# A change to a kernel

A Trainium2 kernel in raw Bass. Each change is traced through the code before it is run; then its result is given, and at the end why.

## The inputs

From the reference program:

~~~python
kernel_name = 'mk_metaformer_d2_conv_nhwc512_r4_d81c88'
~~~

The reference program's inputs, by name, type and shape:

~~~text
x: float32 [4, 32, 32, 128]
L0_conv_qkv_w: float32 [384, 128]
L0_conv_qkv_b: float32 [384]
L0_conv_proj_w: float32 [128, 128]
L0_conv_proj_b: float32 [128]
L0_ffn_router_w: float32 [128, 8]
L0_ffn_w1: float32 [8, 128, 256]
L0_ffn_w2: float32 [8, 256, 128]
L0_ffn_w3: float32 [8, 128, 256]
L1_conv_gamma: float32 [1, 1, 1, 128]
L1_conv_beta: float32 [1, 1, 1, 128]
L1_ffn_router_w: float32 [128, 8]
L1_ffn_router_b: float32 [8]
L1_ffn_w1: float32 [8, 128, 256]
L1_ffn_b1: float32 [8, 256]
L1_ffn_wg: float32 [8, 256, 256]
L1_ffn_bg: float32 [8, 256]
L1_ffn_wv: float32 [8, 256, 256]
L1_ffn_bv: float32 [8, 256]
L1_ffn_w2: float32 [8, 256, 128]
L1_ffn_b2: float32 [8, 128]
~~~

## The kernel

This version passes the check below. Parts that the changes do not touch are left out, as marked.

~~~python
import numpy as np
import concourse.bass as bass
from concourse import mybir
from contextlib import ExitStack
F32 = mybir.dt.float32
F32R = mybir.dt.float32r
BF16 = mybir.dt.bfloat16
I32, U32, U16 = mybir.dt.int32, mybir.dt.uint32, mybir.dt.uint16
ALU = mybir.AluOpType
ACT = mybir.ActivationFunctionType
AXIS_X = mybir.AxisListType.X
P = 128
TOKENS = 4 * 32 * 32
TILES = TOKENS // P
BLOCK = 512
BLOCKS = TOKENS // BLOCK
BT = BLOCK // P
WIN = 64
BW = BLOCK // WIN
HEADS, HD = 16, 8
HP = HEADS // 2
E, FF = 8, 256
FT = FF // P
UNITS = E * FT
GROUPS, MEMBERS = 4, 32
ATT_EPS, TOK_EPS, WHITEN_EPS = 1e-6, 1e-5, 1e-7
NEWTON_STEPS = 3
def constants():
    ch = np.arange(P)
    d = ch % HD
    head = ch // HD
    half = HD // 2
    inv = 1.0 / 10000.0 ** (2 * ((d % half) // 2) / half)
    n = np.arange(WIN)
    place = np.where(d[:, None] < half, n[None, :] // 8, n[None, :] % 8)
    ang = place * inv[:, None]
    cos, sin = np.cos(ang), np.sin(ang) * np.where(d % 2, 1.0, -1.0)[:, None]
    scale = HD ** -0.5
    e = np.arange(E)
    return {
        "ident": np.eye(P),
        "rope": np.concatenate([cos * scale, sin * scale, cos, sin], 1),
        "in_quad": (head[:, None] % 4 == np.arange(4)[None, :]),
        "block_mean": np.full((P, P), 1.0 / BLOCK),
        "same_group": (ch[:, None] // MEMBERS == ch[None, :] // MEMBERS),
        "minus_half": np.full((P, BT), -0.5),
        "first_wins": np.broadcast_to(E - e[None, :], (P, E)),
        "region": np.broadcast_to(REGION * e[None, :], (P, E)),
        "region_end": REGION * e[None, :] + ch[:, None],
        "up_to": np.broadcast_to((e[None, :] <= e[:, None]).reshape(1, E * E), (P, E * E)),
        "slot_no": np.broadcast_to(np.repeat(np.arange(GROUP_MAX), E + 1)[None, :], (P, GROUP_MAX * (E + 1))),
    }
def half_constants():
    one = np.uint16(0x3F80)
    return np.concatenate([np.eye(P), np.triu(np.ones((P, P)), 1), np.ones((P, P))], 1).astype(np.uint16) * one
REGION = TOKENS + P
REGION_ROWS = E * REGION + P
PAIRS = 2 * TOKENS
ROW, GATE_AT, PLACE_AT = 130, 128, 129
OUT_OF_RANGE = 1 << 20
FILL = 16
FILLS = -(-REGION_ROWS // (P * FILL))
UNIT = 8
MOE_GROUPS = (8, 16, 16, 31)
GROUP_AT = tuple(sum(MOE_GROUPS[:g]) for g in range(len(MOE_GROUPS)))
GROUP_MAX = max(MOE_GROUPS)
TILES_MOE = sum(MOE_GROUPS)
REGS = 8
RING = 16
YRING = 4
FLIGHTS = 8
CONST_AT, CONST_WIDTH = {}, 0
for _name, _table in constants().items():
    CONST_AT[_name] = (CONST_WIDTH, _table.shape[1])
    CONST_WIDTH += _table.shape[1]
SMALL_AT, SMALL_WIDTH = {}, 0
for _name, _width in (("qk_bias", 4), ("v_bias", P), ("proj_bias", P), ("router0", E), ("router1", E),
                      ("router1_bias", E), ("gamma", P), ("beta", P), ("b1", UNITS)):
    SMALL_AT[_name] = (SMALL_WIDTH, _width)
    SMALL_WIDTH += _width
PIECES = BLOCKS * BT
BLOCK_STEP = {"a_stats": -8, "a_y": -7, "T": -6, "Q": -5, "Q_turn": -4, "K": -4, "K_turn": -3, "Q0": -3, "Kb0": -2,
              "Q1": -1, "Kb1": -1, "V0": 0, "Vm0": 1, "V1": 2, "Vm1": 3, "J": 7, "J_add": 7, "stats1": 7, "rows": 8, "turn": 9}
UNIT_STEP = {"logits": 10, "route": 11, "gates": 11, "place": 12, "list": 13}
PIECE_STEP = {"S": -1, "max": 0, "sub": 0, "exp": 0, "sum": 1, "norm": 1, "PT": 2, "O": 3}
PUT_STEP = 12
SPLIT_STEP = tuple(3 * e - 6 for e in range(E))
TILE0 = PIECES + 1
FOLD_AT, FOLD_GAP = TILE0 + 28, 5
RAW_AT = 35
WARM_PIECE, WARM_BLOCK, WARM_CHAIN = 8, 6, 3
COV_STEP = {"sum0": 0, "c_stats": 0, "yc": 1, "yturn": 2, "mean": 2, "cov": 3}
HEAD1 = {0: 0, 1: 1, 2: 2, 3: 3, 4: 8, 5: 10, 6: 16, 7: 18}
ROUTE1 = (3, 5, 16, 24)
TILE1 = 8
PUT1 = {0: (4,) * 16, 1: tuple(8 + n // 2 for n in range(16)), 2: tuple(19 + n // 2 for n in range(16)),
        3: tuple(27 + n for n in range(16))}
ORDER = ("up", "Vm0", "Vm1", "O", "S", "J", "V0", "V1", "dn", "out", "xt", "ht",
         "a_y", "Kb0", "Kb1", "rows", "route", "white", "max", "sub", "J_add", "stats1", "a_stats", "Q_turn", "K_turn", "sum", "exp",
         "Q0", "Q1", "norm", "yc", "sum0", "T", "turn", "logits", "gates", "place", "list", "put",
         "PT", "Q", "K", "split", "fold_w", "fold", "c_stats", "yturn", "mean", "cov")
def tile_steps(layer, at):
    for t in range(TILES_MOE):
        T = layer * TILES_MOE + t
        if t % 2 == 0:
            yield at[t] - 1, "xt", layer * PAIRS_MOE + t // 2
        yield at[t], "up", T
        yield at[t] + 1, "ht", T
        yield at[t] + 2, "dn", T
        yield at[t] + 2, "out", T
def first_layer():
    for n in range(BLOCKS):
        for name, s in BLOCK_STEP.items():
            yield BT * n + s, name, n
    for p in range(PIECES):
        for name, s in PIECE_STEP.items():
            yield p + s, name, p
    for u in range(len(MOE_GROUPS)):
        last = BT * (2 * u + 1)
        for name, s in UNIT_STEP.items():
            yield last + s, name, 2 * u + 1 if name == "logits" else u
        for j in range(UNIT):
            for k in range(2):
                yield last + PUT_STEP + (2 * j + k if u == 3 else j), "put", (u * UNIT + j) * 2 + k
    for e in range(E):
        yield SPLIT_STEP[e], "split", e
        yield FOLD_AT + FOLD_GAP * e - 2, "fold_w", e
        yield FOLD_AT + FOLD_GAP * e, "fold", e
    yield from tile_steps(0, [TILE0 + t for t in range(TILES_MOE)])
def between():
    for i in range(BLOCKS):
        for name, s in COV_STEP.items():
            yield i + s, name, i
def second_layer():
    for i in range(BLOCKS):
        b, s, gap = BLOCKS + i, HEAD1[i], 1 if i >= 4 else 0
        yield s, "white", i
        yield s + gap + 0.1, "stats1", b
        yield s + 2 * gap + 0.2, "rows", b
        yield s + 1 + 3 * gap, "turn", b
        if b % 2:
            yield s + 1 + 4 * gap, "logits", b
    for u in range(len(MOE_GROUPS)):
        U, s = len(MOE_GROUPS) + u, ROUTE1[u]
        yield s, "route", U
        yield s, "gates", U
        yield s + (u > 0), "place", U
        yield s + (u > 0), "list", U
        for n in range(2 * UNIT):
            yield PUT1[u][n], "put", U * 2 * UNIT + n
    yield from tile_steps(1, [TILE1 + t for t in range(TILES_MOE)])
def in_order(steps):
    return [(name, i) for _, _, i, name in sorted((s, ORDER.index(name), i, name) for s, name, i in steps)]
PAIRS_MOE = (TILES_MOE + 1) // 2
LAYER0, MIDDLE, LAYER1 = in_order(first_layer()), in_order(between()), in_order(second_layer())
PAIRED = {"S": (0, 4), "PT": (6,), "Q": (6,), "K": (6,)}
COV_BANKS, UP_BANKS, WHITE_BANKS = (4, 5, 6, 7), (0, 7), (6, 4)
BANK = {"T": 2, "V0": 3, "V1": 3, "turn": 3, "O": 2, "J": 3, "logits": 2, "place": 2, "xt": 1, "ht": 5, "dn": 4, "fold": 6}
TURNS = {**PAIRED, "up": UP_BANKS, "white": WHITE_BANKS, "yturn": COV_BANKS, "mean": COV_BANKS, "cov": COV_BANKS}
SIDE, NEWTON0, NEWTON1 = 3, 6, 7
def bank_fills():
    table, needs, filled, turn, pair_end, single_end = {}, {}, [0] * 8, {}, [0] * 8, [0] * 8
    for name, i in LAYER0 + MIDDLE + LAYER1:
        if name in TURNS:
            banks = TURNS[name]
            b = banks[turn.get(banks, 0) % len(banks)]
            turn[banks] = turn.get(banks, 0) + 1
        elif name in BANK:
            b = BANK[name]
        else:
            continue
        needs[name, i] = [(b, filled[b])] if filled[b] else []
        table[name, i] = (b, filled[b])
        filled[b] += 1
        if name in PAIRED:
            pair_end[b + 1] = filled[b]
            if single_end[b + 1]:
                needs[name, i].append((b + 1, single_end[b + 1]))
                single_end[b + 1] = 0
        elif b % 2:
            single_end[b] = filled[b]
            if pair_end[b]:
                needs[name, i].append((b - 1, pair_end[b]))
                pair_end[b] = 0
    return table, needs
FILL_OF, NEEDS = bank_fills()
def build(nc, x, const, halves, small, att_w, proj_w, w13, w2_0, w1gv, w2_1, gv_bias, b2, place, out):
    ctx = ExitStack()
    with ctx:
        def sb(name, shape, dt=F32):
            return ctx.enter_context(nc.sbuf_tensor(name, shape, dt))
        def sem(name):
            return ctx.enter_context(nc.semaphore(name))
        def after(engine, semaphore, count):
            if count > 0:
                engine.wait_ge(semaphore, count)
        X = sb("X", [P, TILES, P])
        C = sb("C", [P, CONST_WIDTH])
        S = sb("S", [P, SMALL_WIDTH])
        qkv_w = sb("qkv_w", [P, 5, P])
        wo = sb("wo", [P, P])
        half = sb("half", [P, 3 * P], U16)
        before_b = half[:, P:2 * P].bitcast(BF16)
        ones_b = half[:, 2 * P:3 * P].bitcast(BF16)
        att_bias = sb("att_bias", [P, P])
        Wh = [sb(f"Wh{l}", [P, E, 2 * FF], F32R) for l in range(2)]
        Wl = [sb(f"Wl{l}", [P, E, 2 * FF], F32R) for l in range(2)]
        W2 = [sb(f"W2_{l}", [P, UNITS, P]) for l in range(2)]
        b1_share = sb("b1_share", [P, UNITS])
        w1_mean = sb("w1_mean", [P, 2, FT])
        place_c = sb("place_c", [P, 2 * TILES], U32)
        pad = sb("pad", [P, ROW])
        rows_a = sb("rows_a", [P, UNIT, 2, ROW])
        rowbuf = sb("rowbuf", [P, RING, ROW])
        xh, xl = (sb(n, [P, 2, 2 * P], F32R) for n in ("xh", "xl"))
        work = sb("work", [P, 6, BLOCK])
        yT = work[:, 0:2, :]
        sg, hh, hT = (work[:, k, :].rearrange("p (s n) -> p s n", s=2) for k in (2, 3, 4))
        raw0 = work[:, 2:4, :]
        ysb = work[:, 5, :].rearrange("p (b n) -> p b n", n=P)
        RAW = FT * (P + 2 * FF)
        spare = sb("spare", [P, UNIT * 2 * ROW])
        rows_c = spare[:, :].rearrange("p (j k n) -> p j k n", j=UNIT, k=2)
        raw1, gv_row = spare[:, 0:RAW], spare[0:E, RAW:RAW + 2 * FF]
        b2buf = spare[:, 0:RING * P].rearrange("p (b n) -> p b n", n=P)
        means = sb("means", [P, P])
        cov_acc = sb("cov_acc", [P, P])
        smax, ssum, srec = (sb(n, [P, BT, HEADS]) for n in ("smax", "ssum", "srec"))
        stats = {n: sb(f"stats_{n}", [P, BT, 6]) for n in "amc"}
        mv = {n: sb(f"mv_{n}", [P, 2, BT, 2]) for n in "amc"}
        var, rstd, nmr = ({n: sb(f"{w}_{n}", [P, 2, BT]) for n in "amc"} for w in ("var", "rstd", "nmr"))
        diag, trace, rtrace, rstrace = (sb(n, [P, 1]) for n in ("diag", "trace", "rtrace", "rstrace"))
        minus_mean = sb("minus_mean", [P, 1])
        lg1, lg2, won, prefix_q = (sb(n, [P, UNIT, E]) for n in ("lg1", "lg2", "won", "prefix_q"))
        top1, top2, first1, first2, esum, erec = (sb(n, [P, UNIT]) for n in (
            "top1", "top2", "first1", "first2", "esum", "erec"))
        expo = sb("expo", [P, UNIT, E + 1])
        chosen = sb("chosen", [P, UNIT, 2, E])
        picked = sb("picked", [P, UNIT, 2, E])
        member = sb("member", [P, UNIT + 1, E], BF16)
        where_f = sb("where_f", [P, UNIT, 2])
        where = sb("where", [P, 2, 2 * UNIT], U32)
        ends = sb("ends", [P, E], U32)
        count = sb("count", [P, 2, 2, E])
        base_e = sb("base_e", [P, E])
        part = sb("part", [1, E, E])
        full_t, left_t, cum_t, quota = (sb(n, [1, E]) for n in ("full_t", "left_t", "cum_t", "quota"))
        done_t = sb("done_t", [1, 2, 2, E])
        cum0 = sb("cum0", [1, E + 1])
        base9 = sb("base9", [1, E + 1])
        passed = sb("passed", [1, GROUP_MAX, E + 2])
        hit, row9 = (sb(n, [1, GROUP_MAX, E + 1]) for n in ("hit", "row9"))
        row_f, exp_f = sb("row_f", [1, GROUP_MAX]), sb("exp_f", [1, GROUP_MAX])
        todo = sb("todo", [1, 2 * len(MOE_GROUPS), 2, 32], I32)
        with ExitStack() as attention:
            def asb(name, shape):
                return attention.enter_context(nc.sbuf_tensor(name, shape, F32))
            ya = asb("ya", [P, BT, P])
            yaT = [work[:, k, :] for k in (4, 5)]
            Q = asb("Q", [P, BLOCK])
            Kbd = asb("Kbd", [P, BW, 4, WIN])
            On = asb("On", [P, BLOCK])
            Sx = asb("Sx", [P, 3, HEADS * WIN])
            tq, tk = asb("tq", [P, 2, BLOCK]), asb("tk", [P, 2, BLOCK])
            kr = tk[:, 0, :]
            PT = asb("PT", [P, HP, P])
            Vm = asb("Vm", [P, BW, 4, HP * HD])
        fetched = sb("fetched", [P, 4, BT, 2 * P])
        rows_b = sb("rows_b", [P, UNIT, 2, ROW])
        yc = sb("yc", [P, 2, BT, P])
        matrices = sb("matrices", [P, 8, P])
        mean_c, cov, covd, sig, N1, tmpn = (matrices[:, k, :] for k in range(6))
        Pm = matrices[:, 6:8, :]
        N2, whiten = covd, cov
        brow = sb("brow", [P, P])
        def features(i):
            return Wh[0][:, i, :].bitcast(F32)
        def on(n):
            return On if n % 2 else spare[:, 0:BLOCK]
        def sx(p):
            k = p % BT
            return Sx[:, k, :] if k < 3 else spare[:, UNIT * ROW:UNIT * ROW + HEADS * WIN]
        def con(name):
            a, w = CONST_AT[name]
            return C[:, a:a + w]
        def par(name):
            a, w = SMALL_AT[name]
            return S[:, a:a + w]
        ident = con("ident")
        bank = ctx.enter_context(nc.psum_tensor("bank", [P, 8, 512], F32))
        bank_full = [sem(f"bank_full{b}") for b in range(8)]
        bank_free = [sem(f"bank_free{b}") for b in range(8)]
        ld_const, ld_small, ld_att, ld_x0, ld_x1, ld_gv, ld_place = (sem(f"ld_{n}") for n in (
            "const", "small", "att", "x0", "x1", "gv", "place"))
        ld_w2 = [sem(f"ld_w2_{l}") for l in range(2)]
        w13_slot = [sem(f"w13_slot{k}") for k in range(2)]
        ld_raw1 = sem("ld_raw1")
        setup, pad_sb, tables_sb = sem("setup"), sem("pad_sb"), sem("tables_sb")
        w0h, w0l, w1h = sem("w0h"), sem("w0l"), sem("w1h")
        w1_ready, share_sb = sem("w1_ready"), sem("share_sb")
        abias_ps, abias_sb = sem("abias_ps"), sem("abias_sb")
        st, mv_sb, var_sb, rstd_sb, nmr_sb, y_sb = ({n: sem(f"{w}_{n}") for n in "amc"} for w in (
            "st", "mv", "var", "rstd", "nmr", "y"))
        q_t, q_m, k_t, k_r, k_bd, v_sb = (sem(n) for n in ("q_t", "q_m", "k_t", "k_r", "k_bd", "v_sb"))
        s_half, s_max, p_exp, p_sum, p_rec, p_nrm, x_bias = (sem(n) for n in (
            "s_half", "s_max", "p_exp", "p_sum", "p_rec", "p_nrm", "x_bias"))
# ... lines 307 to 319 left out
        TRACE_STEP, FIRST_STEP = 10, 13
        region = [nc.dram_tensor(f"region{l}", (REGION_ROWS, ROW), F32).ap() for l in range(2)]
        results = [nc.dram_tensor(f"results{l}", (PAIRS, P), F32).ap() for l in range(2)]
        by_token = [r.rearrange("(p t k) d -> p t (k d)", p=P, k=2) for r in results]
        def xb(i):
            return X[:, i * BT:(i + 1) * BT, :]
        def over_tiles(row):
            return row.unsqueeze(1).to_broadcast([P, BT, P])
        def unit_rows(U):
            if U < len(MOE_GROUPS):
                return (rows_a, rowbuf[:, :, :].rearrange("p (j k) n -> p j k n", k=2), rows_a, rows_c)[U]
            return rows_b if U % 2 else rows_a
        def rows_reused(engine, U):
            last = {2: 0, 4: 2, 6: 4, 7: 5}.get(U)
            if last is not None:
                engine.wait_ge(sorted_in[last], sorted_count(last))
        def sorted_count(U):
            return 16 * (2 * UNIT + (E if U == len(MOE_GROUPS) - 1 else 0))
        block = ctx.enter_context(nc.Block())
        def wait_full(engine, name, i):
            b, k = FILL_OF[name, i]
            engine.wait_ge(bank_full[b], k + 1)
            return b
        def wait_freed(engine, name, i):
            b, k = FILL_OF[name, i]
            engine.wait_ge(bank_free[b], k + 1)
        def free(name, i):
            return bank_free[FILL_OF[name, i][0]]
        def layer_of(T):
            return T // TILES_MOE
        def wait_rows(engine, T):
            k = T % FLIGHTS
            per = [16 * (1 + layer_of(t)) for t in range(k, T + 1, FLIGHTS)]
            engine.wait_ge(row_in[k], sum(per))
        def wait_written(engine, T):
            engine.wait_ge(y_out[T % FLIGHTS], 16 * (T // FLIGHTS + 1))
        def tile_values(engine, T, what, top):
            layer, t = layer_of(T), T % TILES_MOE
            g = max(k for k, at in enumerate(GROUP_AT) if at <= t)
            first = t - GROUP_AT[g]
            _, values = nc.values_load_multi_w_load_instructions(
                todo[0:1, layer * len(MOE_GROUPS) + g, what, first:first + REGS], engines=(engine,), min_val=0,
                max_val=top, skip_runtime_bounds_check_because="the list is clamped where it is made")
            return values
        raw_at = [RAW_AT + FOLD_GAP * e for e in range(E)]
        def sp_tiles(sp, layer):
            for t in range(TILES_MOE):
                T, k = layer * TILES_MOE + t, (layer * TILES_MOE + t) % RING
                if t in GROUP_AT:
                    U = layer * len(MOE_GROUPS) + GROUP_AT.index(t)
# ... lines 370 to 397 left out
        def sp_fetch(sp, layer):
            for i in range(BLOCKS):
                f = layer * BLOCKS + i
                after(sp, x_sum, 2 * (f - 3))
                sp.dma_start(fetched[:, f % 4, :, :], by_token[layer][:, i * BT:(i + 1) * BT, :])\
                    .then_inc(fetched_in[f % 4], 16)
# ... lines 404 to 433 left out
        def pool_power(s, i):
            pool = nc.gpsimd
            pool.wait_ge(var_sb[s], i + 1)
            after(pool, y_sb[s], BT * (i - 1))
            pool.tensor_tensor(rstd[s][:, i % 2, :], var[s][:, i % 2, :], con("minus_half"), ALU.pow).then_inc(rstd_sb[s], 1)
        def pool_step(name, i):
# ... lines 440 to 451 left out
            if name in ("Q0", "Q1"):
                h = int(name[1])
                at = slice(h * BLOCK // 2, (h + 1) * BLOCK // 2)
                wait_freed(pool, "Q", i)
                if i > 0:
                    wait_full(pool, "S", BT * i - 3 + 2 * h)
                pool.tensor_tensor(Q[:, at], tq[:, 0, at], tq[:, 1, at], ALU.add).then_inc(q_m, 1)
            if name == "K_turn":
                wait_freed(pool, "K", i)
# ... lines 461 to 484 left out
            if name == "out":
                T, layer = i, layer_of(i)
                wait_freed(pool, "dn", T)
                if T >= FLIGHTS:
                    wait_written(pool, T - FLIGHTS)
                at = rowbuf[:, T % RING, PLACE_AT:PLACE_AT + 1].bitcast(U32)
                pool.indirect_dma_start(results[layer], bass.IndirectOffsetOnAxis(ap=at, axis=0), ysb[:, T % YRING, :],
                                        None, bounds_check=PAIRS - 1, oob_is_err=False).then_inc(y_out[T % FLIGHTS], 16)
        def pool_put(U, n):
            pool, layer = nc.gpsimd, U // len(MOE_GROUPS)
            if n == 0:
# ... lines 496 to 499 left out
                if layer:
                    pool.wait_ge(region_set[1], 16 * FILLS)
            at = where[:, U % 2, n:n + 1]
            pool.indirect_dma_start(region[layer], bass.IndirectOffsetOnAxis(ap=at, axis=0),
                                    unit_rows(U)[:, n // 2, n % 2, :], None, bounds_check=REGION_ROWS - 1,
                                    oob_is_err=False).then_inc(sorted_in[U], 16)
# ... lines 506 to 536 left out
        def pair_width(q):
            first = 2 * (q % PAIRS_MOE)
            return P * (min(TILES_MOE, first + 2) - first)
        def act_step(name, i):
# ... lines 541 to 584 left out
            if name == "rows":
                u, rows = i // 2, unit_rows(i // 2)
                act.wait_ge(nmr_sb["m"], i + 1)
                if i % 2 == 0:
                    rows_reused(act, u)
                at = BT * (i % 2)
                for k in range(BT):
                    act.activation(rows[:, at + k, 0, 0:P], X[:, (i % BLOCKS) * BT + k, :], ACT.Identity,
                                   bias=nmr["m"][:, i % 2, k:k + 1], scale=rstd["m"][:, i % 2, k:k + 1]).then_inc(y_sb["m"], 1)
                act.wait_ge(y_sb["m"], BT * (i + 1))
                act.activation(rows[:, at:at + BT, 1, 0:P], rows[:, at:at + BT, 0, 0:P], ACT.Copy).then_inc(twin_sb, 1)
            if name == "turn":
                b = wait_full(act, "turn", i)
                act.activation(yT[:, i % 2, :], bank[:, b, :], ACT.Copy).then_inc(free("turn", i), 1)
            if name == "gates":
                act.wait_ge(diff_sb, 2 * i + 2)
                act.activation(expo[:, :, :], expo[:, :, :], ACT.Exp).then_inc(exp_sb, 1)
            if name == "xt":
                w, bias = pair_width(i), float(i // PAIRS_MOE)
                b = wait_full(act, "xt", i)
                if bias:
                    act.activation(xh[:, i % 2, 0:w], bank[:, b, 0:w], ACT.Identity, bias=bias).then_inc(xh_sb, 1)
# ... lines 607 to 634 left out
        def _(act):
            act.dma_start(qkv_w[:, :, :], att_w).then_inc(ld_att, 16)
            act.dma_start(S[:, :], small).then_inc(ld_small, 16)
            act.dma_start(wo[:, :], proj_w).then_inc(ld_att, 16)
            act.wait_ge(ld_const, 32)
            act.wait_ge(setup, 1)
            for name, i in LAYER0:
                act_step(name, i)
            for name, i in MIDDLE:
                act_step(name, i)
            for name, i in LAYER1:
                act_step(name, i)
        routed = [0]
        def mark(ins):
            ins.then_inc(route, 1)
            routed[0] += 1
            return routed[0]
        def hold(count_):
            nc.vector.wait_ge(route, count_)
        def over_experts(row):
            return row.unsqueeze(2).to_broadcast([P, UNIT, E])
        def pick_first(values, best, first, k):
            v = nc.vector
            hold(mark(v.tensor_reduce(best[:, :], values[:, :, :], AXIS_X, ALU.max)))
            hold(mark(v.tensor_tensor(won[:, :, :], values[:, :, :], over_experts(best[:, :]), ALU.is_equal)))
            hold(mark(v.tensor_tensor(won[:, :, :], won[:, :, :],
                                      con("first_wins").unsqueeze(1).to_broadcast([P, UNIT, E]), ALU.mult)))
            hold(mark(v.tensor_reduce(first[:, :], won[:, :, :], AXIS_X, ALU.max)))
            hold(mark(v.tensor_tensor(chosen[:, :, k, :], won[:, :, :], over_experts(first[:, :]), ALU.is_equal)))
        def dve_norm(s, i, block_, eps_):
            dve, v = nc.vector, nc.vector
            for k in range(BT):
                v.bn_stats(stats[s][:, k, :], X[:, block_ * BT + k, :]).then_inc(st[s], 1)
            for k in range(BT):
                dve.wait_ge(st[s], i * BT + k + 1)
                v.bn_aggr(mv[s][:, i % 2, k, :], stats[s][:, k, :]).then_inc(mv_sb[s], 1)
            dve.wait_ge(mv_sb[s], BT * (i + 1))
            after(dve, rstd_sb[s], i - 1)
            v.tensor_scalar(var[s][:, i % 2, :], mv[s][:, i % 2, :, 1], eps_, None, ALU.add).then_inc(var_sb[s], 1)
        def dve_shift(s, i):
            dve = nc.vector
            dve.wait_ge(rstd_sb[s], i + 1)
            nc.vector.scalar_tensor_tensor(out=nmr[s][:, i % 2, :], in0=mv[s][:, i % 2, :, 0], scalar=-1.0, in1=rstd[s][:, i % 2, :],
                                           op0=ALU.mult, op1=ALU.mult).then_inc(nmr_sb[s], 1)
        def rotate(name, i, dst, col, done):
            b, dve = wait_full(nc.vector, name, i), nc.vector
            for h in range(2):
                table = con("rope")[:, (col + h) * WIN:(col + h + 1) * WIN].unsqueeze(1).to_broadcast([P, BW, WIN])
                nc.vector.scalar_tensor_tensor(
                    out=dst[:, h, :].rearrange("p (w m) -> p w m", w=BW),
                    in0=bank[:, b + h, :].rearrange("p (w m) -> p w m", w=BW),
                    scalar=par("qk_bias")[:, col + h:col + h + 1], in1=table, op0=ALU.add, op1=ALU.mult)\
                    .then_inc(free(name, i) if h else done, 1)
        def dve_step(name, i):
# ... lines 689 to 709 left out
            if name == "K_turn":
                after(dve, k_bd, 8 * i)
                rotate("K", i, tk, 2, k_t)
            if name == "max":
                b = wait_full(dve, "S", i)
                v.tensor_reduce(smax[:, i % BT, :], bank[:, b:b + 2, :].rearrange("p b (h m) -> p (b h) m", m=WIN),
                                AXIS_X, ALU.max).then_inc(s_max, 1)
            if name == "sub":
                b = FILL_OF["S", i][0]
# ... lines 719 to 751 left out
            if name == "list":
                dve_list(i)
            if name == "xt":
                w, bias, b = pair_width(i), i // PAIRS_MOE, FILL_OF["xt", i][0]
                dve.wait_ge(xh_sb, i + 1)
                high = xh[:, i % 2, 0:w].bitcast(F32)
                if bias:
                    v.scalar_tensor_tensor(out=xl[:, i % 2, 0:w], in0=bank[:, b, 0:w], scalar=float(bias), in1=high,
                                           op0=ALU.add, op1=ALU.subtract).then_inc(free("xt", i), 1)
                else:
                    v.tensor_tensor(xl[:, i % 2, 0:w], bank[:, b, 0:w], high, ALU.subtract).then_inc(free("xt", i), 1)
            if name == "up":
                b = FILL_OF["up", i][0]
# ... lines 765 to 799 left out
        def dve_sum(f):
            dve, i = nc.vector, f % BLOCKS
            dve.wait_ge(fetched_in[f % 4], 16 * (f // 4 + 1))
            for k in range(2):
                if k:
                    dve.wait_ge(x_sum, 2 * f + 1)
                nc.vector.tensor_tensor(xb(i), xb(i), fetched[:, f % 4, :, k * P:(k + 1) * P], ALU.add).then_inc(x_sum, 1)
# ... lines 807 to 916 left out
            def link(ins):
                ins.then_inc(newton, 1)
                step[0] += 1
                dve.wait_ge(newton, step[0])
# ... lines 921 to 968 left out
        def pe_claim(name, i):
            for b, count_ in NEEDS[name, i]:
                nc.tensor.wait_ge(bank_free[b], count_)
            return FILL_OF[name, i][0]
        def warm(b, n):
            for _ in range(n):
                nc.tensor.matmul(bank[:, b, 0:3 * P], before_b, half[:, :].bitcast(BF16), start=True, stop=True)
        def fill_done(name, i):
            return bank_full[FILL_OF[name, i][0]]
        def pe_step(name, i):
# ... lines 979 to 1053 left out
            if name == "turn":
                b, rows, at = pe_claim("turn", i), unit_rows(i // 2), BT * (i % 2)
                if i >= BLOCKS:
                    warm(b, WARM_BLOCK)
                pe.wait_ge(y_sb["m"], BT * (i + 1))
                for k in range(BT):
                    last = nc.tensor.transpose(bank[:, b, k * P:(k + 1) * P], rows[:, at + k, 0, 0:P], ident)
                last.then_inc(fill_done("turn", i), 1)
            if name == "logits":
# ... lines 1063 to 1069 left out
            if name == "place":
# ... lines 1071 to 1077 left out
                last.then_inc(fill_done("place", i), 1)
            if name == "xt":
                b, first = pe_claim("xt", i), (i // PAIRS_MOE) * TILES_MOE + 2 * (i % PAIRS_MOE)
                for k in range(pair_width(i) // P):
                    wait_rows(pe, first + k)
                    last = nc.tensor.transpose(bank[:, b, k * P:(k + 1) * P], rowbuf[:, (first + k) % RING, 0:P], ident)
                last.then_inc(fill_done("xt", i), 1)
            if name == "up":
                layer, t = layer_of(i), i % TILES_MOE
# ... lines 1087 to 1093 left out
                if i == TILES_MOE:
                    wait_freed(pe, "fold", E - 1)
                b, pair = pe_claim("up", i), layer * PAIRS_MOE + t // 2
                wait_freed(pe, "xt", pair)
                wh, wl = (w[layer][:, bass.ds(experts[i], 1), :].rearrange("p a n -> p (a n)") for w in (Wh, Wl))
                at = slice((t % 2) * P, (t % 2 + 1) * P)
                high, low = xh[:, pair % 2, at], xl[:, pair % 2, at]
                mm(bank[:, b, :], low, wh, start=True, stop=False)
                mm(bank[:, b, :], high, wh, start=False, stop=False)
# ... lines 1103 to 1139 left out
        def pe_fold(e):
            pe, mm = nc.tensor, nc.tensor.matmul
            b = pe_claim("fold", e)
            pe.wait_ge(w1_ready, (FT + 2) * (e + 1))
            pe.wait_ge(share_sb, 2)
            for ht in range(FT):
                mm(bank[:, b, :], raw1[:, ht * P:(ht + 1) * P], raw1[:, FF + ht * 2 * FF:FF + (ht + 1) * 2 * FF],
                   start=(ht == 0), stop=False)
            mm(bank[:, b, :], ident[0:E, e:e + 1].to_broadcast([E, P]), gv_row, start=False, stop=True)\
                .then_inc(fill_done("fold", e), 1)
# ... lines 1150 to 1188 left out
def _tokens(x):
    return x.reshape(8, 8, 2, 2, 8, 2, P).transpose(5, 1, 4, 0, 3, 2, 6).reshape(P, TILES, P)
def _image(y):
    return y.reshape(2, 8, 8, 8, 2, 2, P).transpose(3, 1, 5, 4, 2, 0, 6).reshape(4, 32, 32, P)
def _columns(width, at, **arrays):
    table = np.zeros((P, width), np.float32)
    for name, a in arrays.items():
        col, w = at[name]
        table[:a.shape[0], col:col + w] = a
    return table
# ... lines 1199 to 1229 left out
def kernel(**inputs):
    import concourse.bacc as bacc
    from concourse.bass_utils import run_bass_kernel_spmd
    arrays = {k: np.ascontiguousarray(v) for k, v in _layout({k: np.asarray(v) for k, v in inputs.items()}).items()}
    nc = bacc.Bacc("TRN2", target_bir_lowering=False, num_devices=1)
    aps = {k: nc.dram_tensor(f"{k}_dram", v.shape, mybir.dt.from_np(v.dtype), kind="ExternalInput").ap() for k, v in arrays.items()}
    out = nc.dram_tensor("out_dram", (P, TILES, P), F32, kind="ExternalOutput").ap()
    build(nc, out=out, **aps)
    r = run_bass_kernel_spmd(nc, [{f"{k}_dram": v for k, v in arrays.items()}], core_ids=[0])
    return _image(r.results[0]["out_dram"])
~~~

## The check

Each version is built for the chip and then run in the instruction-level simulator with its race detector on. The run must end, and the outputs must be finite and agree with the reference within bounds. A version can fail by a data race, a semaphore race, a deadlock, NaN or inf, wrong values, a read of memory that it has not written, or a refusal by the build. The simulator fills memory that was never written with NaN and refuses most reads of bytes that still belong to an earlier tile. The race detector takes semaphore waits and drains, with what follows from them, as order. Queue order serves between TensorE's matmuls and transposes, except in the row-tile case below; on another engine it does not order a compute instruction's write after an earlier compute instruction's read, whatever the distance. It also counts as data races, when nothing orders them, two engines on one PSUM bank and 32-partition quadrant, reads included; two matmuls from different row tiles of one tiling mode into one bank and quadrant; and two Pool instructions in which different Q7 cores both read or both write the same 16 partitions, the cores being counted from each operand's start partition. A wait on an engine's compute instruction covers its earlier compute instructions. Most reads of SBUF or PSUM bytes last written under another tensor's name are refused, padding included.

## Change 1, to the kernel above

~~~diff
--- before.py
+++ after.py
@@ -93,7 +93,7 @@
 HEAD1 = {0: 0, 1: 1, 2: 2, 3: 3, 4: 8, 5: 10, 6: 16, 7: 18}
 ROUTE1 = (3, 5, 16, 24)
 TILE1 = 8
-PUT1 = {0: (4,) * 16, 1: tuple(8 + n // 2 for n in range(16)), 2: tuple(19 + n // 2 for n in range(16)),
+PUT1 = {0: (4,) * 16, 1: tuple(8 + n * 7 // 16 for n in range(16)), 2: tuple(19 + n // 2 for n in range(16)),
         3: tuple(27 + n for n in range(16))}
 ORDER = ("up", "Vm0", "Vm1", "O", "S", "J", "V0", "V1", "dn", "out", "xt", "ht",
          "a_y", "Kb0", "Kb1", "rows", "route", "white", "max", "sub", "J_add", "stats1", "a_stats", "Q_turn", "K_turn", "sum", "exp",
@@ -103,7 +103,7 @@
     for t in range(TILES_MOE):
         T = layer * TILES_MOE + t
         if t % 2 == 0:
-            yield at[t] - 1, "xt", layer * PAIRS_MOE + t // 2
+            yield max(at[t] - 2, at[0] - 1), "xt", layer * PAIRS_MOE + t // 2
         yield at[t], "up", T
         yield at[t] + 1, "ht", T
         yield at[t] + 2, "dn", T
~~~

### Trace

1. The diff, hunk by hunk.
   - `PUT1[1]`: the 16 scatters of layer-1 unit U=5 move from `8 + n // 2` to `8 + n * 7 // 16`. This touches the Pool queue, `rows_b`, `where[:, 1]`, `region[1]` and `sorted_in[5]`.
   - `tile_steps`: `xt` of an even tile t moves from `at[t] - 1` to `max(at[t] - 2, at[0] - 1)`. This touches PSUM bank 1, `xh`/`xl` slots `i % 2`, `rowbuf`, `row_in` and `xh_sb`, on PE, ACT and DVE in both layers.

2. Order by hand, with at[t] = A + t.
   - Pair 0 stays at A-1. Pair 1 goes from A+1 to A, and pair 2 from A+3 to A+2.
   - The last pair (t=70) goes to A+68.
   - `ORDER` puts "up", "dn", "out" before "xt", and "ht" after it.
   - Step A+2p-2 is therefore up(2p-2), dn(2p-4), out(2p-4), xt(p), ht(2p-3).
   - xt(p) thus lands between the two `up` tiles of pair p-1.

3. Is `xh[:, p % 2]` overwritten while it is still read?
   - Its old readers are up(2p-4) and up(2p-3), at steps A+2p-4 and A+2p-3. Both precede xt(p) on PE.
   - ACT does `wait_full(act, "xt", i)` on a later PE transpose, which covers them. Matmuls also complete in program order.
   - up(2p-1), which now follows xt(p), reads slot (p-1)%2, the other one.
   - DVE's earlier read of `high` for pair p-2 lies before the release of xt(p-1), which PE claims before filling. ACT inherits that order. Closed.

4. Is `xl` safe?
   - DVE waits `xh_sb, i + 1`. ACT posted that after its own wait on PE, so the old `up` reads are ordered before the write.
   - At the layer edge pair 36 uses slot 0 and pair 35 slot 1. Slot 0's previous user is pair 34, whose tiles are finished. Closed by the same chain.

5. Bank 1.
   - `pe_claim("xt", i)` waits on counts that `bank_fills` recomputes from the new lists. Only `xt` uses bank 1 alone.
   - S and the other pairs use (0,1); the last S is at step 30, and the first xt is still at 32.
   - ACT reads bank 1 first, DVE reads after `xh_sb`, and DVE's release gates the next fill. No two engines meet there.
   - up(2p) still does `wait_freed(pe, "xt", pair)`. The `up` banks (0, 7) keep their own claims and turns.

6. Can an earlier xt wait for something that comes later?
   - PE's own claim needs DVE xt(p-1), which up(2p-2) has already waited for.
   - `wait_rows` needs the gathers of tiles 2p and 2p+1. The ring is 16 deep and the flights 8. Even if a gather needed the write of tile T-8, that is out(2p-7) at A+2p-5, before A+2p-2.
   - The waits in `sp_tiles` are partly left out and are not guessed at.

7. Group starts in layer 1 (A=8), if a gather needs its group's scatters.
   - Tile 8 starts group 1, and xt pair 4 is now at 14.
   - The old puts ended at 8+7=15. The new ones give n=0:8, n=7:8+3=11, n=15:8+105//16=14.
   - At step 14 Pool runs out(4) before the puts. It waits on `dn` 4, which PE runs before xt at step 14 and DVE releases, also before xt. No cycle appears there.
   - Had the puts stayed at 15, out(5) in front of them would need dn(5) at PE step 15, behind xt at 14. The first hunk removes exactly that cycle.
   - Group 2: tile 24, xt at 30, puts 19 to 26. Group 3: tile 40, xt at 46, puts 27 to 42. Group 0: xt at 7, puts at 4.

8. Other Pool work before the puts at 14.
   - stats1 of block 13 is at 11.1; its power step waits on DVE at 11.1 and on ACT rows from before. turn(13) at 14 uses PSUM, which Pool cannot touch.
   - logits of unit 6 is at 15, after the puts.
   - The hidden part of `pool_step` is not shown; any "ht" part of it stood in the same place between xt and put before.

9. Layer 0 (A=33), where the puts are unchanged.
   - Group 1 xt at 39, puts 24 to 31. Group 2 xt at 55, puts 32 to 39. Group 3 xt at 71, puts 40 to 55.
   - `raw_at` e is tile 35+5e, whose xt is no earlier than step 65+5e. fold(e-1) is at 56+5e, so a raw load that waits for it still precedes.

10. Earlier puts of U=5: is their source ready?
    - n=0 stays at 8, with place at 6, so the entry waits in `pool_put` stand where they did. Later scatters read the same `where` and `rows_b`.
    - The next `rows_b` user, U=7, waits `sorted_in[5]` through `rows_reused`, with an unchanged total of 256. All 16 n remain, in rising order.

11. `row_in` semaphores: PE's wait for tile T comes earlier than before, so the gather of T+8 on that semaphore is no closer to it.

12. Weighing: no race or cycle is found. The riskiest new access is ACT's write of `xh[:, p % 2]`, closed by `wait_full(act, "xt", i)` behind both old `up` tiles. The riskiest schedule point is pair 4 of layer 1 at step 14, closed by the `PUT1[1]` change. What remains is a hidden wait in `sp_tiles`. The forecast is a pass.

Verdict before the run: it passes the check (chance of passing: 87 in 100).

### Result

The version passed the check. It also gave the right result on a Trainium2 chip.

## Why change 1 passed

A near version deadlocked:

~~~text
DeadlockException: Deadlock detected!
simulate(): machine quiescent with 11 timeline(s) still parked — deadlock:
  Core 0: SP waits for PL, PL waits for DVE, DVE waits for ACT, ACT waits for PE, PE waits for SP.
  Core 0: SP is stuck at I-899 (EventSemaphore, just before kernel.py:360): sorted_in5 (Sem193) is 224 and must be >= 256. PL I-2970 (DMACopy, kernel.py:503) would add 16, but comes 4 instructions after I-2964, where PL is stuck; 1 more instruction would add to it.
[cut]
~~~

From that version to this one:

~~~diff
--- before.py
+++ after.py
@@ -94,5 +94,5 @@
 ROUTE1 = (3, 5, 16, 24)
 TILE1 = 8
-PUT1 = {0: (4,) * 16, 1: tuple(8 + n // 2 for n in range(16)), 2: tuple(19 + n // 2 for n in range(16)),
+PUT1 = {0: (4,) * 16, 1: tuple(8 + n * 7 // 16 for n in range(16)), 2: tuple(19 + n // 2 for n in range(16)),
         3: tuple(27 + n for n in range(16))}
 ORDER = ("up", "Vm0", "Vm1", "O", "S", "J", "V0", "V1", "dn", "out", "xt", "ht",
~~~

The risky point is layer 1, group 1, whose gathers wait for all 16 scatters of U=5. With `max(at[t] - 2, at[0] - 1)`, the `xt` of tile 8 (pair 4 of the layer) stands at step 14.

The new `tuple(8 + n * 7 // 16 ...)` puts n=14 and n=15 at 8 + 6 = 14. On Pool they follow `out` of layer tile 4, whose `dn` is also at 14. `ORDER` places "dn" and "out" before "xt", so PE has issued that `dn`, and DVE reaches its release, before either needs the gathered rows. SP then reaches its count.

The near version keeps `8 + n // 2`, so n=14 and n=15 fall at 15. Its message says `sorted_in5` is 224, which is 14 × 16, and must be at least 256: exactly those two are missing. Pool is likely parked in `out` of layer tile 5, at `wait_freed(pool, "dn", T)`, because that stands at 15 ahead of the puts. DVE likely sits at `dve.wait_ge(xh_sb, i + 1)`, ACT at `wait_full(act, "xt", i)` and PE at `wait_rows`, which matches the printed chain SP, PL, DVE, ACT, PE, SP.

The deciding rule comes from the code and the message: each queue runs in its listed order, so a scatter must not stand behind work that needs its own gather. The chip run was also right.

The trace in hindsight. The forecast was right. Step 7 decided it: it put `xt` at 14 and the last put at 8 + 105//16 = 14, and said that old puts at 15 would lie behind out(5), whose dn(5) is behind xt at 14. The near version's 224 = 14 × 16 confirms this. One side remark in step 5 is false: of the paired fills only S uses banks (0, 1), in turn with (4, 5), while `PAIRED` puts PT, Q and K on bank 6 with 7; its conclusion for bank 1 stands, since the last S is at step 30. Step 7 took the gather's need for its group's scatters as a condition, since `sp_tiles` is partly left out; the message settles it with SP waiting for 256 on `sorted_in5`. Steps 6, 9 and 11 also rested on left-out SP lines (gather order, raw loads), and step 8 on hidden `pool_step` lines; the pass shows no deadlock there.

To carry over. When a software-pipelined schedule moves a consumer such as `xt` one step earlier, check for each group start that the last producer it waits for (here n=14 and n=15 of the puts) is not queued behind work that depends on that consumer.
